# A change to a kernel

A Trainium2 kernel in raw Bass. Each change is traced through the code before it is run; then its result is given, and at the end why.

## The kernel

This version passes the check below. Parts that the changes do not touch are left out, as marked.

~~~python
from contextlib import ExitStack
import concourse.bass as bass
from concourse import mybir
F32 = mybir.dt.float32
F32R = mybir.dt.float32r
I32 = mybir.dt.int32
ALU = mybir.AluOpType
ACT = mybir.ActivationFunctionType
AXX = mybir.AxisListType.X
P = 128
EPS = 1e-5
LOG_EPS = 1e-8
# ... lines 13 to 15 left out
I, F, G, O = range(4)
def sync_names(nc, ctx, names):
    return {n: ctx.enter_context(nc.semaphore(n)) for n in names.split()}
def four_layers(nc, x_in, adj, adjT, Wg0, bg0, Wg1, bg1, WihT, WhhT, bihT, bhhT, WqkvT, Wo, W2, bias2,
                WlvT, a_col, WoutT, src_row, src_col, dst_row, dst_col, out):
    B = x_in.shape[0]
    T = C = P
    SKIPS = WihT.shape[1] // (4 * P)
    HEADS = a_col.shape[1]
    DH = C // HEADS
    E = src_row.shape[1]
# ... lines 27 to 29 left out
    with ExitStack() as ctx:
        def sb(name, shape, dt=F32):
            return ctx.enter_context(nc.sbuf_tensor(name, shape, dt))
        passed = ctx.enter_context(nc.semaphore("passed"))
        def wait_apart(eng, sem, value):
            eng.wait_ge(sem, value)
            eng.sem_inc(passed, 1)
        def scope():
            stack = ctx.enter_context(ExitStack())
            return stack, lambda name, shape, dt=F32: stack.enter_context(nc.sbuf_tensor(name, shape, dt))
        x = sb("x", [P, B, C])
        ps = ctx.enter_context(nc.psum_tensor("ps", [P, 8, 512], F32))
        ident = sb("ident", [P, P])
        ones = sb("ones", [P, P])
        w_g = sb("w_g", [P, 2, P])
        cut0 = sb("cut0", [P, P])
        add1 = sb("add1", [P, P])
        b_lstm = sb("b_lstm", [P, SKIPS * 4])
        adjT_sb = sb("adjT_sb", [P, P])
        m_qk = sb("m_qk", [P, P])
        w_vo = sb("w_vo", [P, P])
        adj_causal = sb("adj_causal", [P, P])
        adj_ul = sb("adj_ul", [P, 2, P])
# ... lines 53 to 59 stand in the diff
        hot_s = sb("hot_s", [P, E])
        hot_d = sb("hot_d", [P, E], F32R)
        hot_sd = sb("hot_sd", [P, E], F32R)
        hot_sT = sb("hot_sT", [P, EC, P])
        hot_dT = sb("hot_dT", [P, EC, P])
        same = sb("same", [P, EC, E])
        cut_f = sb("cut_f", [P, E])
        cut_b = sb("cut_b", [P, E])
        log_a = sb("log_a", [P, EC])
        half = sb("half", [P, NB])
        stats = sb("stats", [P, NB, 6])
        mv = sb("mv", [P, NB, 2])
        rstd = sb("rstd", [P, NB])
        shift = sb("shift", [P, NB])
        hn = sb("hn", [P, NB, C])
        def norm_stats(b0, k, n, done, slot=0):
            for j in range(k, k + n):
                nc.vector.bn_stats(stats[:, slot + j],
                                   x[:, bass.ds(b0 + j, 1), :].rearrange("p a c -> p (a c)")).then_inc(done, 1)
        def norm_aggr(k, n, done):
            for j in range(k, k + n):
                nc.vector.bn_aggr(mv[:, j], stats[:, j]).then_inc(done, 1)
        def norm_apply(b0, k, n, done, slot=0):
            for j in range(k, k + n):
                nc.vector.tensor_scalar(hn[:, slot + j], x[:, bass.ds(b0 + j, 1), :].rearrange("p a c -> p (a c)"),
                                        mv[:, slot + j, 0:1], rstd[:, slot + j:slot + j + 1], ALU.subtract,
                                        ALU.mult).then_inc(done, 1)
        GB = NB // 2
        A = [sync_names(nc, ctx, " ".join(f"{n}{g}" for n in
# ... lines 89 to 98 left out
            nc.gpsimd.tensor_scalar(r, mv[:, g * GB:(g + 1) * GB, 1], EPS, None, ALU.add).then_inc(sa(g, "a_var"), 1)
            pool.wait_ge(sa(g, "a_var"), i + 1)
            nc.gpsimd.tensor_tensor(r, r, half[:, 0:GB], ALU.pow).then_inc(sa(g, "a_rstd"), 1)
            sh = shift[:, g * GB:(g + 1) * GB]
            nc.gpsimd.tensor_scalar(sh, mv[:, g * GB:(g + 1) * GB, 0], -1.0, None, ALU.mult).then_inc(
                sa(g, "a_nmean"), 1)
            pool.wait_ge(sa(g, "a_rstd"), i + 1)
            pool.wait_ge(sa(g, "a_nmean"), i + 1)
            nc.gpsimd.tensor_tensor(sh, sh, r, ALU.mult).then_inc(sa(g, "a_shift"), 1)
        def relu_norm(act, i, g, k, n):
            if k == 0:
                act.wait_ge(sa(g, "a_shift"), i + 1)
            for j in range(g * GB + k, g * GB + k + n):
                nc.scalar.activation(hn[:, j], x[:, bass.ds(turn_start(i) + j, 1), :].rearrange("p a c -> p (a c)"),
                                     ACT.Relu, bias=shift[:, j:j + 1], scale=rstd[:, j:j + 1]).then_inc(
                                         sa(g, "a_hn"), 1)
        part0, tmp0 = scope()
        w_hi = tmp0("w_hi", [P, 2, SKIPS, 4, P], F32R)
# ... lines 117 to 122 stand in the diff
        b_ih = tmp("b_ih", [P, SKIPS * 4])
        b_hh = tmp("b_hh", [P, SKIPS * 4])
        adj_sb = tmp("adj_sb", [P, P])
        wqkvT = tmp("wqkvT", [P, 3, P])
        wo_sb = tmp("wo_sb", [P, P])
        adj_diag = tmp("adj_diag", [P, P])
        a_sb = tmp("a_sb", [P, HEADS])
        iota_e = tmp("iota_e", [P, E])
        ends_row = tmp("ends_row", [P, 2, E], I32)
        ends_rowf = tmp("ends_rowf", [P, 2, E])
        ends_col = tmp("ends_col", [P, 2, EC], I32)
        ends_colf = tmp("ends_colf", [P, EC, 2])
        key_row = tmp("key_row", [P, E])
        key_col = tmp("key_col", [P, EC])
        is_less = tmp("is_less", [P, E])
        rank = tmp("rank", [P, EC])
        perm = tmp("perm", [P, EC, E])
        rep = tmp("rep", [P, 2, EC, P])
        srt = tmp("srt", [P, 2, E])
        srt_col = tmp("srt_col", [P, EC, 2])
        picked = tmp("picked", [P, EC, P])
        S = sync_names(nc, ctx, "ld_e ld_x0 ld_lstm ld_w ld_x1 ld_x pool_made dve_made w_high w_low pool_link dve_link "
                                "act_link pe_srt pe_w pe_b0 pe_adj")
        with nc.Block() as block:
            @block.sync
            def _(sp):
                ends = ((ends_row[:, 0], src_row.to_broadcast([P, E])), (ends_row[:, 1], dst_row.to_broadcast([P, E])),
                        (ends_col[:, 0], src_col), (ends_col[:, 1], dst_col))
                for dst, s in ends:
                    sp.dma_start(dst, s).then_inc(S["ld_e"], 16)
                sp.dma_start(x[:, 0:NB, :], x_in[0:NB].rearrange("b t c -> t b c")).then_inc(S["ld_x0"], 16)
                for dst, s in ((w_raw[:, 0], WihT), (w_raw[:, 1], WhhT), (b_ih[:], bihT), (b_hh[:], bhhT)):
                    sp.dma_start(dst, s).then_inc(S["ld_lstm"], 16)
                for dst, s in ((adj_sb[:], adj), (adjT_sb[:], adjT), (w_g[:, 0], Wg0), (w_g[:, 1], Wg1),
# ... lines 157 to 163 stand in the diff
                    sp.dma_start(x[:, i * NB:(i + 1) * NB, :],
                                 x_in[i * NB:(i + 1) * NB].rearrange("b t c -> t b c")).then_inc(
                                     S["ld_x1" if i == 1 else "ld_x"], 16)
            n_e, n_lstm, n_w = 4 * 16, 4 * 16, 13 * 16
            w_all, hi_all, lo_all = ([w[:, a].rearrange(how) for a in range(2)] for w, how in (
                (w_raw, "p n -> p n"), (w_hi, "p s g h -> p (s g h)"), (w_lo, "p s g h -> p (s g h)")))
            @block.gpsimd
            def _(pool):
                n = [0]
                def link(ins):
                    n[0] += 1
                    ins.then_inc(S["pool_link"], 1)
                    pool.wait_ge(S["pool_link"], n[0])
                link(nc.gpsimd.iota(iota_e[:], pattern=[[1, E]], base=0, channel_multiplier=0,
                                    allow_small_or_imprecise_dtypes=True))
                link(nc.gpsimd.iota(iota_p[:], pattern=[[P, EC]], base=0, channel_multiplier=1,
                                    allow_small_or_imprecise_dtypes=True))
# ... lines 181 to 187 left out
                pool.wait_ge(S["ld_w"], n_w)
# ... lines 189 to 191 left out
                pool.wait_ge(S["w_high"], 2)
                nc.gpsimd.tensor_tensor(lo_all[1], w_all[1], hi_all[1].bitcast(F32), ALU.subtract).then_inc(
# ... lines 194 to 205 left out
            def _(dve):
                n = [0]
                def link(ins):
                    n[0] += 1
                    ins.then_inc(S["dve_link"], 1)
                    dve.wait_ge(S["dve_link"], n[0])
# ... lines 212 to 232 left out
                dve.wait_ge(S["pe_srt"], 1)
                link(nc.vector.tensor_copy(srt[:].rearrange("p k e -> p (k e)"), ps[:, 0, :]))
                link(nc.vector.tensor_copy(srt_col[:], ps[:, 1, 0:2 * EC].rearrange("p (c k) -> p c k", k=2)))
                link(nc.vector.tensor_scalar(hot_s[:], srt[:, 0], iota_p[:, 0:1], None, ALU.is_equal))
                link(nc.vector.tensor_scalar(hot_d[:], srt[:, 1], iota_p[:, 0:1], None, ALU.is_equal))
                link(nc.vector.tensor_tensor(hot_sd[:], hot_s[:], hot_d[:].bitcast(F32), ALU.add))
                nc.vector.memset(is_less[:, 0:1], 0.0).then_inc(S["dve_made"], 1)
                for c in range(EC):
                    link(nc.vector.tensor_scalar(hot_sT[:, c], iota_e[:, 0:P], srt_col[:, c, 0:1], None, ALU.is_equal))
                    link(nc.vector.tensor_scalar(hot_dT[:, c], iota_e[:, 0:P], srt_col[:, c, 1:2], None, ALU.is_equal))
                    link(nc.vector.tensor_scalar(same[:, c], srt[:, 0], srt_col[:, c, 0:1], None, ALU.is_equal))
                link(nc.vector.memset(cut_f[:, 0:1], CUT))
                link(nc.vector.memset(cut_b[:, E - 1:E], CUT))
                link(nc.vector.tensor_tensor(is_less[:, 1:E], srt[:, 0, 1:E], srt[:, 0, 0:E - 1], ALU.not_equal))
                link(nc.vector.tensor_scalar(cut_f[:, 1:E], is_less[:, 1:E], CUT, None, ALU.mult))
                link(nc.vector.tensor_copy(cut_b[:, 0:E - 1], cut_f[:, 1:E]))
                dve.wait_ge(S["ld_lstm"], n_lstm)
# ... lines 250 to 255 stand in the diff
                link(nc.vector.tensor_scalar(cut0[:], b0_part[:], -1.0, None, ALU.mult))
                link(nc.vector.tensor_copy(diag_bc[:], ps[:, 2, 0:P]))
                link(nc.vector.tensor_scalar(m_qk[:], ps[:, 3, 0:P], float(C) ** -0.5, None, ALU.mult))
                link(nc.vector.tensor_copy(w_vo[:], ps[:, 3, P:2 * P]))
                dve.wait_ge(S["pe_adj"], 1)
                link(nc.vector.tensor_tensor(picked[:], ps[:, 4, 0:EC * P].rearrange("p (c m) -> p c m", c=EC),
                                             hot_dT[:], ALU.mult))
                link(nc.vector.tensor_reduce(rank[:], picked[:], AXX, ALU.add))
                nc.vector.tensor_scalar(rank[:], rank[:], LOG_EPS, None, ALU.add).then_inc(S["dve_made"], 1)
                dve.wait_ge(S["pe_b0"], 1)
                link(nc.vector.tensor_tensor(add1[:], ps[:, 6, 0:P], b1_bc[:], ALU.add))
            @block.scalar
            def _(act):
                for g in range(2):
                    relu_norm(act, 0, g, 0, GB)
# ... lines 271 to 276 stand in the diff
            @block.tensor
            def _(pe):
                pe.wait_ge(S["dve_made"], 1)
                for k in range(2):
                    for c in range(EC):
                        nc.tensor.matmul(ps[:, 0, k * E:(k + 1) * E], rep[:, k, c], perm[:, c],
                                         start=(c == 0), stop=(c == EC - 1))
                for r in range(EC):
                    for c in range(EC):
                        ins = nc.tensor.matmul(ps[:, 1, 2 * r:2 * r + 2], perm[:, c, r * P:(r + 1) * P],
                                               ends_colf[:, c], start=(c == 0), stop=(c == EC - 1))
                ins.then_inc(S["pe_srt"], 1)
                pe.wait_ge(S["ld_w"], n_w)
                pe.wait_ge(S["pool_made"], 2)
                nc.tensor.matmul(ps[:, 2, 0:P], ones[:], adj_diag[:], start=True, stop=True)
                nc.tensor.matmul(ps[:, 5, 0:P], ones[:], adjT_sb[:], start=True, stop=True)
                nc.tensor.matmul(ps[:, 3, 0:P], wqkvT[:, 0], wqkvT[:, 1], start=True, stop=True)
# ... lines 294 to 303 left out
        CH = GB * T // 512
        CB = 512 // T
        hT = tmp0("hT", [P, 2, GB, T])
        u = tmp0("u", [P, 2, GB, C])
        H = tmp0("H", [P, 2, GB, T])
        H_hi = tmp0("H_hi", [P, 2, GB, T], F32R)
        H_lo = tmp0("H_lo", [P, 2, GB, T], F32R)
# ... lines 311 to 317 left out
        for p in range(1, SKIPS + 1):
            nb = min(GB, 512 // (T // p))
            for b0 in range(0, GB, nb):
                steps += [(p, j, j == p - 1, b0, nb, T // p) for j in range(p)]
# ... lines 322 to 352 left out
        def at(buf, p, j, b0, nb, w):
            return buf[:, b0:b0 + nb, j:j + p * (w - 1) + 1:p]
# ... lines 355 to 361 left out
        def flat(buf, nb, w):
            return buf[:, 0:nb * w].rearrange("p (b w) -> p b w", b=nb)
# ... lines 364 to 369 left out
        with nc.Block() as block:
            @block.gpsimd
            def _(pool):
                def item(i, g, n, more, _):
                    k = n - STEP
                    if 0 <= k < NS - 1 and inner[k]:
                        h32, h_hi, h_lo = hidden(k, g)
                        pool.wait_ge(sa(g, "a_h32"), i * (NS - 1) + k + 1)
                        nc.gpsimd.tensor_tensor(h_lo, h32, h_hi.bitcast(F32), ALU.subtract).then_inc(
# ... lines 379 to 383 left out
            def _(dve):
# ... lines 385 to 392 left out
                def item(i, g, n, more, before):
                    if n == W0:
                        for c in range(CH):
                            dve.wait_ge(sa(g, "a_w0p"), i * CH + c + 1)
                            nc.vector.tensor_tensor(
                                hT[:, g, c * CB:(c + 1) * CB], ps[:, 4 * g + 2 + c].rearrange("p (b t) -> p b t", b=CB),
                                cut0[:].unsqueeze(1).to_broadcast([P, CB, T]), ALU.max).then_inc(sa(g, "a_w0"), 1)
                    elif n == U1:
                        for c in range(CH):
                            dve.wait_ge(sa(g, "a_up"), i * CH + c + 1)
                            nc.vector.tensor_tensor(
                                u[:, g, c * CB:(c + 1) * CB], ps[:, 4 * g + 2 + c].rearrange("p (b c) -> p b c", b=CB),
                                add1[:].unsqueeze(1).to_broadcast([P, CB, C]), ALU.add).then_inc(sa(g, "a_u"), 1)
                        norm_piece(i + 1, g, n)
                    elif n == A1:
                        for c in range(CH):
                            dve.wait_ge(sa(g, "a_H"), i * CH + c + 1)
                            nc.vector.scalar_tensor_tensor(
                                H_lo[:, g, c * CB:(c + 1) * CB].rearrange("p b t -> p (b t)"), ps[:, 4 * g + c], 0.0,
                                H_hi[:, g, c * CB:(c + 1) * CB].rearrange("p b t -> p (b t)").bitcast(F32),
                                ALU.max, ALU.subtract).then_inc(sa(g, "a_Hlo"), 1)
                        norm_piece(i + 1, g, n)
                    elif n == OUT and before:
                        for c in range(CH):
                            dve.wait_ge(sa(g, "a_outp"), i * CH - CH + c + 1)
                            xs = x[:, bass.ds(i * NB - NB + g * GB + c * CB, CB), :]
                            nc.vector.tensor_tensor(xs, xs, ps[:, 4 * g + 2 + c].rearrange("p (b c) -> p b c", b=CB),
                                                    ALU.add).then_inc(sa(g, "a_out"), 1)
                    elif n >= STEP:
# ... lines 422 to 439 left out
                        if k < NS - 1:
                            nc.vector.tensor_tensor(h_hi, go, tc, ALU.mult).then_inc(sa(g, "a_hid"), 1)
                            nc.vector.tensor_tensor(h32, go, tc, ALU.mult).then_inc(sa(g, "a_h32"), 1)
                            if not inner[k]:
                                dve.wait_ge(sa(g, "a_h32"), i * (NS - 1) + k + 1)
                                nc.vector.tensor_tensor(_lo, h32, h_hi.bitcast(F32), ALU.subtract).then_inc(
# ... lines 446 to 450 left out
            def _(act):
                def item(i, g, n, more, _):
                    if n == A0:
                        for c in range(CH):
                            act.wait_ge(sa(g, "a_axp"), i * CH + c + 1)
                            nc.scalar.activation(u[:, g, c * CB:(c + 1) * CB],
                                                 ps[:, 4 * g + c].rearrange("p (b t) -> p b t", b=CB),
                                                 ACT.Copy).then_inc(sa(g, "a_ax"), 1)
                    elif n == A1:
                        for c in range(CH):
                            act.wait_ge(sa(g, "a_Hp"), i * CH + c + 1)
                            nc.scalar.activation(H_hi[:, g, c * CB:(c + 1) * CB],
                                                 ps[:, 4 * g + c].rearrange("p (b t) -> p b t", b=CB),
                                                 ACT.Relu).then_inc(sa(g, "a_H"), 1)
# ... lines 465 to 476 left out
                def cell_tanh(i, g, n, more, _):
# ... lines 478 to 488 left out
            def _(pe):
                def term(g, k, m, z, src, v_hi, v_lo, start, stop, half):
                    p, _, _, _, nb, w = steps[k]
                    dst = gate_bank(g, k, m)[:, 0:nb * w]
                    if half == 0:
                        nc.tensor.matmul(dst, w_hi[:, src, p - 1, z], v_hi, start=start, stop=False)
                        return nc.tensor.matmul(dst, w_lo[:, src, p - 1, z], v_hi, start=False, stop=False)
                    return nc.tensor.matmul(dst, w_hi[:, src, p - 1, z], v_lo, start=False, stop=stop)
# ... lines 497 to 505 left out
                def step(i, g, k):
                    p, j, last, b0, nb, w = steps[k]
                    gates = list(enumerate(gates_of[k]))
                    if k == 0:
                        pe.wait_ge(sa(g, "a_Hlo"), i * CH + CH)
                    if j == 0:
                        v = (at(H_hi[:, g], p, j, b0, nb, w), at(H_lo[:, g], p, j, b0, nb, w))
                        src = 0
                    else:
                        v = (hid_hi[:, g, 0:nb * w], hid_lo[:, g, 0:nb * w])
                        src = 1
                    if k > 0 and not apart[k]:
                        pe.wait_ge(sa(g, "a_hid"), i * NS + k)
                    for m, z in gates[:2]:
                        if apart[k] and gates_before[k] + m >= 4:
                            pe.wait_ge(sa(g, "a_gate"), i * TG + gates_before[k] + m - 3)
                        term(g, k, m, z, src, *v, j == 0, True, 0)
                    if k > 0 and not apart[k]:
                        pe.wait_ge(lo_sem(g, k - 1), lo_count(i, k - 1))
                        if apart[k - 1]:
                            pe.wait_ge(lo_sem(g, k - 2), lo_count(i, k - 2))
                    for m, z in gates[:2]:
                        term(g, k, m, z, src, *v, j == 0, True, 1).then_inc(sa(g, "a_gatep"), 1)
                    for m, z in gates[2:]:
                        if apart[k]:
                            pe.wait_ge(sa(g, "a_gate"), i * TG + gates_before[k] + m - 3)
                        term(g, k, m, z, src, *v, j == 0, True, 0)
                        term(g, k, m, z, src, *v, j == 0, True, 1).then_inc(sa(g, "a_gatep"), 1)
                def item(i, g, n, more, before):
                    if n == A0:
                        if before:
                            pe.wait_ge(sa(g, "a_gate"), i * TG)
                        for c in range(CH):
                            pe.wait_ge(sa(g, "a_hn"), i * GB + (c + 1) * CB)
                            for b in range(CB):
                                ins = nc.tensor.matmul(ps[:, 4 * g + c, b * T:(b + 1) * T],
                                                       hn[:, g * GB + c * CB + b], adjT_sb[:], start=True, stop=True)
                            ins.then_inc(sa(g, "a_axp"), 1)
                    elif n == OUT:
                        if before:
                            pe.wait_ge(sa(g, "a_hid"), i * NS)
                            for c in range(CH):
                                for b in range(CB):
                                    ins = nc.tensor.transpose(ps[:, 4 * g + 2 + c, b * T:(b + 1) * T],
# ... lines 550 to 559 left out
                    elif n == U1:
                        for c in range(CH):
                            pe.wait_ge(sa(g, "a_w0"), i * CH + c + 1)
                            for b in range(CB):
                                ins = nc.tensor.matmul(ps[:, 4 * g + 2 + c, b * C:(b + 1) * C],
                                                       hT[:, g, c * CB + b], w_g[:, 1], start=True, stop=True)
                            ins.then_inc(sa(g, "a_up"), 1)
                    elif n == A1:
                        for c in range(CH):
                            pe.wait_ge(sa(g, "a_u"), i * CH + c + 1)
                            for b in range(CB):
                                ins = nc.tensor.matmul(ps[:, 4 * g + c, b * T:(b + 1) * T], u[:, g, c * CB + b],
                                                       adjT_sb[:], start=True, stop=True)
                            ins.then_inc(sa(g, "a_Hp"), 1)
                    else:
                        step(i, g, n - STEP)
                interleave(pe, [(input_share, 0, 0), (input_share, 1, 1), (item, 0, 0), (item, 1, 1)])
        part0.close()
        part, tmp = scope()
        W1 = 4
        QB = NB // W1
        hT1 = tmp("hT1", [P, W1, QB, T])
        hmT = tmp("hmT", [P, W1, QB, T])
        val = tmp("val", [P, W1, QB, C])
        prob = tmp("prob", [P, W1, QB, T])
        probT = tmp("probT", [P, W1, QB, T])
# ... lines 586 to 588 left out
        S = sync_names(nc, ctx, "b_stats b_aggr b_var b_rstd b_hn b_hTp b_hT b_qp b_q b_vp b_v b_sp b_s b_max b_e b_pTp "
# ... lines 590 to 592 left out
        def pipeline(engine, stage):
            def turn(i, first, last):
                for step in range(W1):
                    for what, behind in BESIDE:
                        g = step - behind
# ... lines 598 to 605 left out
            for step in range(max(behind for _, behind in BESIDE)):
                for what, behind in BESIDE:
                    if behind > step:
                        stage(TURNS - 1, what, step - behind + W1, False, True)
# ... lines 610 to 612 left out
        def by4(ap, n=QB):
            return ap.rearrange("p (b t) -> p b t", b=n)
# ... lines 615 to 621 left out
        with nc.Block() as block:
            @block.gpsimd
            def _(pool):
                def stage(i, what, g, more, before):
# ... lines 626 to 629 left out
            def _(dve):
                def stage(i, what, g, more, before):
                    count = i * W1 + g + 1
                    if what == SCORE:
                        dve.wait_ge(S["b_sp"], count)
                        nc.vector.tensor_tensor(prob[:, g], by4(bank(SCORE, g)),
                                                adj_causal[:].unsqueeze(1).to_broadcast([P, QB, T]),
# ... lines 637 to 644 left out
                    elif what == OUT1:
# ... lines 646 to 650 left out
                        for b in range(QB):
                            xs = x[:, bass.ds(i * NB + g * QB + b, 1), :].rearrange("p a c -> p (a c)")
                            ins = nc.vector.scalar_tensor_tensor(xs, bank(OUT1, g)[:, b * C:(b + 1) * C],
# ... lines 654 to 662 left out
            def _(act):
                def copy(sem, count, dst, src, done, func=ACT.Copy):
                    act.wait_ge(sem, count)
                    nc.scalar.activation(dst, by4(src), func).then_inc(done, 1)
                def stage(i, what, g, more, before):
                    count = i * W1 + g + 1
                    if what == HT:
                        copy(S["b_hTp"], count, hT1[:, g], bank(HT, g), S["b_hT"], ACT.Relu)
# ... lines 671 to 685 left out
            def _(pe):
                def four(dst, product, done):
                    for b in range(QB):
                        ins = product(dst[:, b * T:(b + 1) * T], b)
                    ins.then_inc(done, 1)
                def stage(i, what, g, more, before):
                    count = i * W1 + g + 1
                    if what == HT:
                        if before:
                            pe.wait_ge(S["b_hn"], (count - W1) * QB)
                        four(bank(HT, g), lambda dst, b: nc.tensor.transpose(dst, hn[:, g * QB + b], ident[:]),
# ... lines 697 to 701 left out
                    elif what == VAL:
                        if before or g > 0:
                            pe.wait_ge(S["b_v"], count - 1)
                        four(bank(VAL, g), lambda dst, b: nc.tensor.matmul(dst, hT1[:, g, b], w_vo[:],
                                                                           start=True, stop=True), S["b_vp"])
                    elif what == SCORE:
# ... lines 708 to 710 left out
                        four(bank(SCORE, g), lambda dst, b: nc.tensor.matmul(dst, hmT[:, g, b], hT1[:, g, b],
                                                                             start=True, stop=True), S["b_sp"])
                    elif what == PT:
                        pe.wait_ge(S["b_e"], count)
                        four(bank(PT, g), lambda dst, b: nc.tensor.transpose(dst, prob[:, g, b], ident[:]),
                             S["b_pTp"])
                    elif what == OUT1:
# ... lines 718 to 721 left out
                        four(bank(OUT1, g), lambda dst, b: nc.tensor.matmul(dst, probT[:, g, b], val[:, g, b],
# ... lines 723 to 725 left out
        part, tmp = scope()
        hr = tmp("hr2", [P, NB, C])
        z0 = tmp("z0", [P, W1, QB, T])
        z12 = tmp("z12", [P, W1, QB, 2, T])
        xb = tmp("xb", [P, NB, C])
        S = sync_names(nc, ctx, "c_stats c_aggr c_var c_rstd c_hn c_hr c_xb c_zp c_z0 c_z12 c_op c_o")
# ... lines 732 to 745 left out
        with nc.Block() as block:
            @block.gpsimd
            def _(pool):
# ... lines 749 to 753 left out
                def spread(i, g, more, before):
                    if before:
                        pool.wait_ge(S["c_o"], i * W1 - W1 + g + 1)
                    nc.gpsimd.tensor_tensor(xb[:, g * QB:(g + 1) * QB], x[:, bass.ds(i * NB + g * QB, QB), :],
                                            bias2_bc[:].unsqueeze(1).to_broadcast([P, QB, C]),
                                            ALU.add).then_inc(S["c_xb"], 1)
                    if more:
                        group_rstd(pool, NORM2, i * W1 + g, g)
                def gather(i, g, more, before):
                    if more:
# ... lines 764 to 768 left out
            def _(dve):
                def spread(i, g, more, before):
                    dve.wait_ge(S["c_zp"], i * W1 + g + 1)
                    nc.vector.scalar_tensor_tensor(z0[:, g], by4(ps[:, 4 * (g % 2)]), 0.0,
                                                   diag_bc[:].unsqueeze(1).to_broadcast([P, QB, T]),
                                                   ALU.max, ALU.mult).then_inc(S["c_z0"], 1)
                    if more:
                        norm_stats((i + 1) * NB, g * QB, QB, S["c_stats"])
                def gather(i, g, more, before):
                    dve.wait_ge(S["c_xb"], i * W1 + g + 1)
                    dve.wait_ge(S["c_op"], i * W1 + g + 1)
                    nc.vector.tensor_tensor(x[:, bass.ds(i * NB + g * QB, QB), :], by4(ps[:, 4 * (g % 2) + 3]),
                                            xb[:, g * QB:(g + 1) * QB], ALU.add).then_inc(S["c_o"], 1)
                    if more:
                        dve.wait_ge(S["c_rstd"], i * W1 + g + 1)
                        norm_apply((i + 1) * NB, g * QB, QB, S["c_hn"])
                def aggr(i, g, more, before):
                    if more:
                        wait_apart(dve, S["c_stats"], i * NB + (g + 1) * QB)
                        norm_aggr(g * QB, QB, S["c_aggr"])
                def spread_and_aggr(i, g, more, before):
                    spread(i, g, more, before)
                    aggr(i, g, more, before)
                one_behind(dve, spread_and_aggr, gather)
            @block.scalar
            def _(act):
                with act.Fori(0, TURNS) as i:
                    for g in range(W1):
                        act.wait_ge(S["c_zp"], i * W1 + g + 1)
                        nc.scalar.activation(z12[:, g].rearrange("p b k t -> p (b k t)").rearrange(
                            "p (a n) -> p a n", a=2), ps[:, 4 * (g % 2) + 1:4 * (g % 2) + 3],
                                             ACT.Copy).then_inc(S["c_z12"], 1)
            @block.tensor
            def _(pe):
                def spread(i, g, more, before):
# ... lines 804 to 808 left out
                    for b in range(QB):
                        nc.tensor.transpose(ps[:, k, b * T:(b + 1) * T], hn[:, g * QB + b], ident[:])
                    for b in range(QB):
                        ins = nc.tensor.matmul(ps[:, k + 1 + b // 2, (b % 2) * 2 * T:(b % 2 + 1) * 2 * T],
                                               hr[:, g * QB + b], adj_ul[:].rearrange("p k t -> p (k t)"),
                                               start=True, stop=True)
                    ins.then_inc(S["c_zp"], 1)
                def gather(i, g, more, before):
                    k = 4 * (g % 2)
                    pe.wait_ge(S["c_z0"], i * W1 + g + 1)
                    pe.wait_ge(S["c_z12"], i * W1 + g + 1)
                    if before or g > 1:
                        pe.wait_ge(S["c_o"], i * W1 + g - 1)
                    for b in range(QB):
                        dst = ps[:, k + 3, b * C:(b + 1) * C]
                        nc.tensor.matmul(dst, z0[:, g, b], w2_sb[:, 0], start=True, stop=False)
                        nc.tensor.matmul(dst, z12[:, g, b, 0], w2_sb[:, 1], start=False, stop=False)
                        ins = nc.tensor.matmul(dst, z12[:, g, b, 1], w2_sb[:, 2], start=False, stop=True)
                    ins.then_inc(S["c_op"], 1)
                one_behind(pe, spread, gather)
        part.close()
# ... lines 830 to 846 stand in the diff
                step(1, True, 3)
                with engine.Fori(2, NG - 3) as n:
                    step(n, True, 3)
                for n in range(NG - 3, NG):
                    step(n, True, NG - 1 - n)
            @block.gpsimd
            def _(pool):
# ... lines 854 to 861 stand in the diff
                    pool.wait_ge(S["d_var"], n + 1)
                    nc.gpsimd.tensor_tensor(rstd[:, 0:QB], rstd[:, 0:QB], half[:, 0:QB], ALU.pow).then_inc(
                        S["d_rstd"], 1)
                    pool.wait_ge(S["d_nmean"], n + 1)
                    pool.wait_ge(S["d_rstd"], n + 1)
                    nc.gpsimd.tensor_tensor(shift[:, 0:QB], shift[:, 0:QB], rstd[:, 0:QB], ALU.mult).then_inc(
                        S["d_shift"], 1)
                scale_and_shift(0, False)
                with pool.Fori(1, NG) as n:
                    scale_and_shift(n, True)
            @block.vector
            def _(dve):
                def norm_sums(n, before=True):
                    norm_stats(n * QB, 0, QB, S["d_stats"])
                    wait_apart(dve, S["d_stats"], n * QB + QB)
                    if before:
                        wait_apart(dve, S["d_shift"], n)
                    norm_aggr(0, QB, S["d_aggr"])
                def normalise(n, before=True):
# ... lines 881 to 894 stand in the diff
                        norm_sums(n + 3)
                    if before:
                        add_log(n - 1)
                    for k in range(2):
                        dve.wait_ge(S["d_rl"], n * 2 + k + 1)
                        nc.vector.scalar_tensor_tensor(
                            lr[:, 2 * k:2 * k + 2].rearrange("p b e -> p (b e)"), ps[:, 3 + k], SLOPE, rl[:, k],
                            ALU.mult, ALU.add).then_inc(S["d_lr"], 1)
                def add_log(n):
                    dve.wait_ge(S["d_lgp"], n + 1)
                    nc.vector.tensor_tensor(lg[:, :, bass.ds(n * GH, GH)],
                                            ps[:, 5, 0:EC * GH].rearrange("p (c m) -> p c m", c=EC),
                                            log_a[:].unsqueeze(2).to_broadcast([P, EC, GH]), ALU.add).then_inc(
                                                S["d_lg"], 1)
# ... lines 909 to 914 stand in the diff
                add_log(NG - 1)
            @block.scalar
            def _(act):
                def relu_norm(n, before=True):
# ... lines 919 to 943 stand in the diff
                            act.wait_ge(S["d_lr"], n * 2)
# ... lines 945 to 958 stand in the diff
                def logits(n, before=True):
                    if before:
                        pe.wait_ge(S["d_lg"], n)
                    pe.wait_ge(S["d_lr"], n * 2 + 2)
                    for b in range(QB):
                        for c in range(EC):
                            col = c * GH + b * HEADS
# ... lines 966 to 984 stand in the diff
                    pe.wait_ge(S["d_xql"], n + 1)
                    for k in range(2):
                        for b in range(2):
                            dst = ps[:, 3 + k, b * E:(b + 1) * E]
                            nc.tensor.matmul(dst, xq_hi[:, 2 * k + b], hot_sd[:], start=True, stop=False)
                            ins = nc.tensor.matmul(dst, xq_lo[:, 2 * k + b], hot_sd[:], start=False, stop=True)
                        ins.then_inc(S["d_zp"], 1)
                transpose(0)
                steps_of(pe, step)
                logits(NG - 1)
        fwd = tmp("fwd", [P, BH, E])
        bwd = tmp("bwd", [P, BH, E])
        expT = tmp("expT", [P, BH, E])
        ex = tmp("ex", [P, EC, B * HEADS])
        att = tmp("att", [P, EC, B * HEADS])
        xv_hi = tmp("xv_hi", [P, QB * C], F32R)
        xv_lo = tmp("xv_lo", [P, QB * C], F32R)
        va = tmp("va", [P, EC, QB, C])
        y3 = tmp("y3", [P, QB, T])
        S = sync_names(nc, ctx, "e_lgTp e_fb e_m e_sub e_exp e_exTp e_ex e_denp e_inv e_att e_xvh e_xvl e_vp e_va "
                                "e_yp e_y e_op e_o e_st")
        with nc.Block() as block:
            @block.sync
            def _(sp):
                with sp.Fori(0, NG) as n:
                    sp.wait_ge(S["e_o"], n + 1)
                    sp.dma_start(out[bass.ds(n * QB, QB)].rearrange("b t c -> t b c"),
                                 x[:, bass.ds(n * QB, QB), :]).then_inc(S["e_st"], 16)
                sp.wait_ge(S["e_st"], 16 * NG)
            @block.gpsimd
            def _(pool):
                def low_values(n):
                    pool.wait_ge(S["e_xvh"], n + 1)
                    nc.gpsimd.tensor_tensor(xv_lo[:], xv[:, bass.ds(n * QB, QB), :].rearrange("p b c -> p (b c)"),
                                            xv_hi[:].bitcast(F32), ALU.subtract).then_inc(S["e_xvl"], 1)
# ... lines 1020 to 1022 left out
            def _(dve):
                for s in range(BH):
# ... lines 1025 to 1033 left out
                    nc.vector.tensor_tensor(bwd[:, s], src, fwd[:, s], ALU.subtract).then_inc(S["e_sub"], 1)
# ... lines 1035 to 1038 left out
                def attention(n):
                    cols = bass.ds(n * GH, GH)
# ... lines 1041 to 1044 left out
                def weigh(n):
                    dve.wait_ge(S["e_att"], n + 1)
                    for k in range(2):
                        for c in range(EC):
                            if k == 0:
                                dve.wait_ge(S["e_vp"], n * EC + c + 1)
                            nc.vector.tensor_tensor(
                                va[:, c, k * HB:(k + 1) * HB].rearrange("p b (h d) -> p (b h) d", h=HEADS),
                                ps[:, c, k * HB * C:(k + 1) * HB * C].rearrange("p (n d) -> p n d", d=DH),
                                att[:, c, bass.ds(n * GH + k * HB * HEADS, HB * HEADS)].unsqueeze(2).to_broadcast(
                                    [P, HB * HEADS, DH]),
                                ALU.mult).then_inc(S["e_va"], 1)
                def finish(n):
                    xs = x[:, bass.ds(n * QB, QB), :]
                    dve.wait_ge(S["e_op"], n + 1)
                    nc.vector.tensor_tensor(xs, xs, by4(ps[:, 7]), ALU.add).then_inc(S["e_o"], 1)
# ... lines 1061 to 1068 left out
            def _(act):
                def high_values(n, before):
# ... lines 1071 to 1073 left out
                    nc.scalar.activation(xv_hi[:], xv[:, bass.ds(n * QB, QB), :].rearrange("p b c -> p (b c)"),
                                         ACT.Copy).then_inc(S["e_xvh"], 1)
                def copy_y(n):
                    act.wait_ge(S["e_yp"], n + 1)
                    nc.scalar.activation(y3[:], by4(ps[:, 6]), ACT.Copy).then_inc(S["e_y"], 1)
# ... lines 1079 to 1089 left out
            def _(pe):
# ... lines 1091 to 1114 left out
                def aggregate(n):
                    for b in range(QB):
                        if b % HB == 0:
                            pe.wait_ge(S["e_va"], (2 * n + b // HB + 1) * EC)
                        for c in range(EC):
                            ins = nc.tensor.matmul(ps[:, 6, b * T:(b + 1) * T], va[:, c, b], hot_sT[:, c],
                                                   start=(c == 0), stop=(c == EC - 1))
                    ins.then_inc(S["e_yp"], 1)
                def project(n, before):
# ... lines 1124 to 1126 left out
                    for b in range(QB):
                        ins = nc.tensor.matmul(ps[:, 7, b * C:(b + 1) * C], y3[:, b], w_out[:], start=True, stop=True)
# ... lines 1129 to 1139 left out
def kernel(x, adj, L0_gnn_Wg0, L0_gnn_bg0, L0_gnn_Wg1, L0_gnn_bg1, L0_gnn_Wih, L0_gnn_Whh, L0_gnn_bih, L0_gnn_bhh,
# ... lines 1141 to 1149 left out
    laid = {
        "x_in": x, "adj": adj, "adjT": np.asarray(adj).T,
        "Wg0": L0_gnn_Wg0, "bg0": np.asarray(L0_gnn_bg0)[:, None],
        "Wg1": L0_gnn_Wg1, "bg1": np.asarray(L0_gnn_bg1)[None, :],
        "WihT": np.asarray(L0_gnn_Wih).reshape(skips * gates, hid).T,
        "WhhT": np.asarray(L0_gnn_Whh).reshape(skips * gates, hid).T,
        "bihT": np.asarray(L0_gnn_bih).reshape(-1, hid).T, "bhhT": np.asarray(L0_gnn_bhh).reshape(-1, hid).T,
        "WqkvT": np.asarray(L1_gnn_Wqkv).T, "Wo": L1_gnn_Wo,
        "W2": L2_gnn_W, "bias2": np.asarray(L2_gnn_bias)[None, :],
        "WlvT": np.concatenate([np.asarray(L3_gnn_W_lin).T, np.asarray(L3_gnn_W_val).T], axis=1),
        "a_col": a_rep, "WoutT": np.asarray(L3_gnn_W_out).T,
        "src_row": np.asarray(L3_gnn_src)[None, :], "src_col": np.asarray(L3_gnn_src).reshape(-1, 128).T,
        "dst_row": np.asarray(L3_gnn_dst)[None, :], "dst_col": np.asarray(L3_gnn_dst).reshape(-1, 128).T,
# ... lines 1163 to 1172 left out
~~~

## The check

Each version is built for the chip and then run in the instruction-level simulator with its race detector on. The run must end, and the outputs must be finite and agree with the reference within bounds. A version can fail by a data race, a semaphore race, a deadlock, NaN or inf, wrong values, a read of memory that it has not written, or a refusal by the build. The simulator fills memory that was never written with NaN and refuses most reads of bytes that still belong to an earlier tile.

## Change 1, to the kernel above

~~~diff
--- before.py
+++ after.py
@@ -53,7 +53,8 @@
         diag_bc = sb("diag_bc", [P, P])
         w2_sb = sb("w2_sb", [P, 3, P])
         bias2_bc = sb("bias2_bc", [P, P])
-        w_lv = sb("w_lv", [P, 2, P])
+        lv_hi = sb("lv_hi", [P, 2 * P], F32R)
+        lv_lo = sb("lv_lo", [P, 2 * P], F32R)
         w_out = sb("w_out", [P, P])
         a_blk = sb("a_blk", [P, HEADS])
         iota_p = sb("iota_p", [P, EC])
@@ -117,6 +118,7 @@
         w_lo = tmp0("w_lo", [P, 2, SKIPS, 4, P], F32R)
         part, tmp = scope()
         w_raw = tmp("w_raw", [P, 2, SKIPS * 4 * P])
+        w_lv = tmp("w_lv", [P, 2 * P])
         b0_col = tmp("b0_col", [P, 1])
         b1_bc = tmp("b1_bc", [P, P])
         b0_part = tmp("b0_part", [P, P])
@@ -157,7 +159,7 @@
                                (b0_col[:], bg0), (b1_bc[:], bg1.to_broadcast([P, P])), (a_sb[:], a_col),
                                (wqkvT[:], WqkvT.rearrange("(k d) c -> d k c", d=P)), (wo_sb[:], Wo),
                                (w2_sb[:], W2.rearrange("k f o -> f k o")),
-                               (w_lv[:].rearrange("p k c -> p (k c)"), WlvT), (w_out[:], WoutT),
+                               (w_lv[:], WlvT), (w_out[:], WoutT),
                                (bias2_bc[:], bias2.to_broadcast([P, P]))):
                     sp.dma_start(dst, s).then_inc(S["ld_w"], 16)
                 for i in range(1, TURNS):
@@ -250,6 +252,8 @@
                 link(nc.vector.tensor_tensor(b_lstm[:], b_ih[:], b_hh[:], ALU.add))
                 dve.wait_ge(S["w_high"], 1)
                 link(nc.vector.tensor_tensor(lo_all[0], w_all[0], hi_all[0].bitcast(F32), ALU.subtract))
+                dve.wait_ge(S["w_high"], 3)
+                link(nc.vector.tensor_tensor(lv_lo[:], w_lv[:], lv_hi[:].bitcast(F32), ALU.subtract))
                 dve.wait_ge(S["pe_w"], 1)
                 link(nc.vector.tensor_scalar(b0_part[:], ps[:, 5, 0:P], b0_col[:, 0:1], None, ALU.mult))
                 nc.vector.memset(is_less[:, 0:1], 0.0).then_inc(S["dve_made"], 1)
@@ -271,6 +275,8 @@
                 act.wait_ge(S["ld_lstm"], n_lstm)
                 for k in range(2):
                     nc.scalar.activation(hi_all[k], w_all[k], ACT.Copy).then_inc(S["w_high"], 1)
+                act.wait_ge(S["ld_w"], n_w)
+                nc.scalar.activation(lv_hi[:], w_lv[:], ACT.Copy).then_inc(S["w_high"], 1)
                 act.wait_ge(S["dve_made"], 4)
                 act.wait_ge(S["pool_made"], 2)
                 nc.scalar.activation(log_a[:], rank[:], ACT.Ln).then_inc(S["act_link"], 1)
@@ -830,17 +836,23 @@
         part, tmp = scope()
         NG = B // QB
         HB = QB // 2
+        NV = 1
         GH = QB * HEADS
         BH = B * HEADS // P
         xv = tmp("xv", [P, B, C])
-        hT3 = tmp("hT3", [P, QB, T])
+        hT_hi = tmp("hT_hi", [P, QB, T], F32R)
+        hT_lo = tmp("hT_lo", [P, QB, T], F32R)
         rl = tmp("rl", [P, 2, 512])
         xq_hi = tmp("xq_hi", [P, QB, C], F32R)
         xq_lo = tmp("xq_lo", [P, QB, C], F32R)
         lr = tmp("lr", [P, QB, E])
         lg = tmp("lg", [P, EC, B * HEADS])
-        S = sync_names(nc, ctx, "d_stats d_aggr d_var d_rstd d_nmean d_shift d_hns d_hnv d_hTp d_hT d_xqp d_xvp d_xqh d_xql "
+        S = sync_names(nc, ctx, "d_stats d_aggr d_var d_rstd d_nmean d_shift d_hns d_hnv d_hTp d_hTh d_hTl d_xp d_xqh d_xql "
                                 "d_xv d_zp d_rl d_lr d_lgp d_lg")
+        def part_of_x(k):
+            return ps[:, 1:3].rearrange("p a (b k c) -> p a b k c", b=2, k=2)[:, :, :, k]
+        def by22(buf):
+            return buf[:].rearrange("p (a b) c -> p a b c", a=2)
         with nc.Block() as block:
             def steps_of(engine, step):
                 step(0, False, 3)
@@ -854,8 +866,8 @@
                 def scale_and_shift(n, before):
                     wait_apart(pool, S["d_aggr"], n * QB + QB)
                     if before:
-                        wait_apart(pool, S["d_hns"], n * HB)
-                        wait_apart(pool, S["d_hnv"], n * HB)
+                        wait_apart(pool, S["d_hns"], n * (QB - NV))
+                        wait_apart(pool, S["d_hnv"], n * NV)
                     nc.gpsimd.tensor_scalar(rstd[:, 0:QB], mv[:, 0:QB, 1], EPS, None, ALU.add).then_inc(S["d_var"], 1)
                     nc.gpsimd.tensor_scalar(shift[:, 0:QB], mv[:, 0:QB, 0], -1.0, None, ALU.mult).then_inc(
                         S["d_nmean"], 1)
@@ -881,14 +893,20 @@
                     dve.wait_ge(S["d_shift"], n + 1)
                     if before:
                         dve.wait_ge(S["d_hTp"], n)
-                    for j in range(HB):
+                    for j in range(NV):
                         nc.vector.tensor_scalar(hn[:, j], x[:, bass.ds(n * QB + j, 1), :].rearrange("p a c -> p (a c)"),
                                                 rstd[:, j:j + 1], shift[:, j:j + 1], ALU.mult, ALU.add).then_inc(
                                                     S["d_hnv"], 1)
+                def low_hT(n):
+                    dve.wait_ge(S["d_hTh"], n + 1)
+                    nc.vector.scalar_tensor_tensor(hT_lo[:], by4(ps[:, 0]), 0.0, hT_hi[:].bitcast(F32),
+                                                   ALU.max, ALU.subtract).then_inc(S["d_hTl"], 1)
                 def step(n, before, more):
                     dve.wait_ge(S["d_xqh"], n + 1)
-                    nc.vector.tensor_tensor(xq_lo[:], by4(ps[:, 1]), xq_hi[:].bitcast(F32), ALU.subtract).then_inc(
-                        S["d_xql"], 1)
+                    nc.vector.tensor_tensor(by22(xq_lo), part_of_x(0), by22(xq_hi).bitcast(F32),
+                                            ALU.subtract).then_inc(S["d_xql"], 1)
+                    if more > 0:
+                        low_hT(n + 1)
                     if more > 1:
                         normalise(n + 2)
                     if more == 3:
@@ -909,6 +927,7 @@
                 norm_sums(0, before=False)
                 normalise(0, False)
                 norm_sums(1)
+                low_hT(0)
                 normalise(1)
                 norm_sums(2)
                 steps_of(dve, step)
@@ -919,25 +938,23 @@
                     act.wait_ge(S["d_shift"], n + 1)
                     if before:
                         act.wait_ge(S["d_hTp"], n)
-                    for j in range(HB, QB):
+                    for j in range(NV, QB):
                         nc.scalar.activation(hn[:, j], x[:, bass.ds(n * QB + j, 1), :].rearrange("p a c -> p (a c)"),
                                              ACT.Relu, bias=shift[:, j:j + 1], scale=rstd[:, j:j + 1]).then_inc(
                                                  S["d_hns"], 1)
-                def copy_hT(n, before=True):
+                def high_hT(n):
                     act.wait_ge(S["d_hTp"], n + 1)
-                    if before:
-                        act.wait_ge(S["d_xvp"], n)
-                    nc.scalar.activation(hT3[:], by4(ps[:, 0]), ACT.Relu).then_inc(S["d_hT"], 1)
+                    nc.scalar.activation(hT_hi[:], by4(ps[:, 0]), ACT.Relu).then_inc(S["d_hTh"], 1)
                 def step(n, before, more):
-                    act.wait_ge(S["d_xqp"], n + 1)
-                    nc.scalar.activation(xq_hi[:], by4(ps[:, 1]), ACT.Copy).then_inc(S["d_xqh"], 1)
+                    act.wait_ge(S["d_xp"], n + 1)
+                    nc.scalar.activation(by22(xq_hi), part_of_x(0), ACT.Copy).then_inc(S["d_xqh"], 1)
+                    if more > 0:
+                        high_hT(n + 1)
                     if more > 1:
                         relu_norm(n + 2)
-                    if more > 0:
-                        copy_hT(n + 1)
-                    act.wait_ge(S["d_xvp"], n + 1)
-                    nc.scalar.activation(xv[:, bass.ds(n * QB, QB), :], by4(ps[:, 2]), ACT.Copy).then_inc(
-                        S["d_xv"], 1)
+                    act.wait_ge(S["d_xql"], n + 1)
+                    nc.scalar.activation(xv[:, bass.ds(n * QB, QB), :].rearrange("p (k b) c -> p k b c", k=2),
+                                         part_of_x(1), ACT.Copy).then_inc(S["d_xv"], 1)
                     for k in range(2):
                         act.wait_ge(S["d_zp"], n * 2 + k + 1)
                         if k == 0 and before:
@@ -945,14 +962,14 @@
                         nc.scalar.activation(rl[:, k], ps[:, 3 + k], ACT.Relu, scale=1.0 - SLOPE).then_inc(
                             S["d_rl"], 1)
                 relu_norm(0, False)
-                copy_hT(0, False)
+                high_hT(0)
                 relu_norm(1)
                 steps_of(act, step)
             @block.tensor
             def _(pe):
                 def transpose(n):
-                    pe.wait_ge(S["d_hnv"], n * HB + HB)
-                    pe.wait_ge(S["d_hns"], n * HB + HB)
+                    pe.wait_ge(S["d_hnv"], (n + 1) * NV)
+                    pe.wait_ge(S["d_hns"], (n + 1) * (QB - NV))
                     for b in range(QB):
                         ins = nc.tensor.transpose(ps[:, 0, b * T:(b + 1) * T], hn[:, b], ident[:])
                     ins.then_inc(S["d_hTp"], 1)
@@ -966,19 +983,19 @@
                             ins = nc.tensor.matmul(ps[:, 5, col:col + HEADS], lr[:, b, c * P:(c + 1) * P], a_blk[:],
                                                    start=True, stop=True)
                     ins.then_inc(S["d_lgp"], 1)
-                def linear(k, done):
+                def step(n, before, more):
+                    pe.wait_ge(S["d_hTh"], n + 1)
+                    pe.wait_ge(S["d_hTl"], n + 1)
+                    if before:
+                        pe.wait_ge(S["d_xv"], n)
                     for b in range(QB):
-                        ins = nc.tensor.matmul(ps[:, 1 + k, b * C:(b + 1) * C], hT3[:, b], w_lv[:, k],
-                                               start=True, stop=True)
-                    ins.then_inc(done, 1)
-                def step(n, before, more):
-                    pe.wait_ge(S["d_hT"], n + 1)
-                    linear(0, S["d_xqp"])
+                        dst = ps[:, 1 + b // 2, (b % 2) * 2 * C:(b % 2 + 1) * 2 * C]
+                        nc.tensor.matmul(dst, hT_hi[:, b], lv_hi[:], start=True, stop=False)
+                        nc.tensor.matmul(dst, hT_hi[:, b], lv_lo[:], start=False, stop=False)
+                        ins = nc.tensor.matmul(dst, hT_lo[:, b], lv_hi[:], start=False, stop=True)
+                    ins.then_inc(S["d_xp"], 1)
                     if more > 0:
                         transpose(n + 1)
-                    if before:
-                        pe.wait_ge(S["d_xv"], n)
-                    linear(1, S["d_xvp"])
                     if before:
                         logits(n - 1, not (isinstance(n, int) and n == 1))
                     pe.wait_ge(S["d_xqh"], n + 1)
~~~

### Trace

1. The diff in order.
   - `w_lv` leaves the persistent buffers; `lv_hi` and `lv_lo` ([P, 256], F32R) enter them.
   - `w_lv` [P, 256] is now in the setup scope, and its DMA is rewritten.
   - DVE setup waits `w_high` 3 and writes `lv_lo`.
   - ACT setup waits `ld_w`, writes `lv_hi` and increments `w_high`.
   - Fourth layer: `hT3` becomes `hT_hi`/`hT_lo`, `NV = 1` is added, semaphores are renamed, and views `part_of_x` and `by22` appear.
   - Pool: counts `n*(QB-NV)` and `n*NV`.
   - DVE: `range(NV)`, `low_hT`, and `xq_lo` from banks 1 and 2.
   - ACT: `range(NV, QB)`, `high_hT`, reordered step, `xv` after `d_xql`.
   - PE: new transpose counts; one loop of three matmuls per b into banks 1 and 2.

2. Sizes. `by4` views a 512-column bank with n=QB blocks of 128, so QB=4, HB=2, and NV=1 gives one DVE slot and three ACT slots. Persistent growth is 1 KiB per partition, setup growth one more, and the fourth layer gains 2 KiB for the split hT. B and HEADS are not printed, so a total cannot be formed. Space is left as a residual risk.

3. Setup: does the third `w_high` increment disturb the older waits? ACT issues `hi_all[0]`, `hi_all[1]`, `lv_hi` in order, giving 1, 2, 3. Pool's wait for 2 still means both `hi_all` writes, because the Trainium skill (PSUM) describes the ScalarE queue as strict FIFO and all increments come from that one engine. DVE waits 1, then 3. `w_lv` has landed when DVE reads it, since ACT waited `ld_w` 13*16 before the third increment; the DMA list still has 13 entries. `lv_lo` is written under its own name after `lv_hi` is complete.

4. Setup: a cycle? ACT now waits `ld_w` before `dve_made` 4. The DMAs come from sync and need nothing from DVE or ACT. DVE waits `w_high` 3 before `pe_w`; ACT reaches 3 without `pe_w`. No cycle. PE consumes `lv_*` only in a later Block, and `part` holds only the raw copy by then.

5. Are the views right? `WlvT` is [lin | val], 256 columns. For b=3, `dst` is bank 2, columns 256 to 511. `part_of_x(0)` at a=1, b=1, k=0 is bank 2, columns 256 to 383: lin of batch 3. `by22(xq_hi)` a=1, b=1 is batch 3. `part_of_x(1)` gives columns 384 to 511, and the `xv` split "(k b)" with k=2 has the same order. The a and b steps in PSUM are 512 and 256 elements, and each later dim stays inside the partition. Each instruction has at most one PSUM tensor input. Outputs are in SBUF.

6. Matmul groups: with b=0 then b=1 in bank 1, b=1's `start=True` clears the bank's bits. The group for b=0 has already ended with its third matmul, so no partial sum is lost. Each `dst` is 256 columns, inside one bank. All operands are F32R, each produced by an instruction with F32R output. The dropped lo*lo term matches the split used for the LSTM weights in `term`.

7. Bank 0 and hT, n=0. PE transposes 0, `d_hTp`=1. ACT `high_hT(0)` gives `d_hTh`=1; DVE `low_hT(0)` waits for it, then gives `d_hTl`=1. The two reads of bank 0 are therefore ordered. PE step 0 waits both, multiplies, `d_xp`=1, then `transpose(1)` overwrites bank 0: both readers are finished.
   Can `high_hT(1)` overwrite `hT_hi` under a reader? ACT waited `d_xp` 1, which follows the matmuls, and these followed `d_hTl` 1. `low_hT(1)` waits `d_hTh` 2, which follows the same `d_xp`, so `hT_lo` is free too. Middle n=5: PE needs 6 and 6, `transpose(6)` follows, and `low_hT(6)` waits 7. The pattern holds.

8. Banks 1 and 2, three users. PE writes, then `d_xp` n+1. ACT reads lin and gives `d_xqh` n+1; DVE reads lin after it and gives `d_xql` n+1; ACT waits `d_xql` n+1 before reading val. Without that wait the two reads would share banks; the Trainium skill (PSUM) says two engines on one bank and quadrant collide even when both read. Here the wait separates them. PE's next write waits `d_xv` n+1, which follows both other reads. Between them ACT reads bank 0 in `high_hT(n+1)` while DVE may read banks 1 and 2: different banks. `low_hT(n+1)` on bank 0 may overlap ACT's val read, again in different banks, while PE is on banks 3 to 5.

9. `xq_hi`/`xq_lo` reuse: ACT rewrites `xq_hi` after `d_xp` n+1. PE's older hot_sd matmuls are earlier in its program, and matmuls complete in order as the Trainium skill (TensorE) states. The previous DVE read of `xq_hi` preceded `d_xql` n, hence `d_xv` n, which PE awaited. DVE writes `xq_lo` behind `d_xqh` n+1. All closed.

10. hn counts. First trip: DVE writes slot 0, `d_hnv`=1; ACT writes slots 1 to 3, `d_hns`=3; `transpose(0)` waits 1 and 3. Middle n=5: waits 6 and 18. Last n=NG-1: NG and 3*NG, all produced. Pool for n=1 waits 3 and 1, meaning batch 0's users of rstd and shift are done. Overwriting hn for n+2 waits `d_hTp` n+2 in both engines. The DVE slot lacks relu, but both halves apply it after the transpose (`ACT.Relu`, `ALU.max` with 0.0), so values agree.

11. Deadlock in the loop. Prologue: DVE `low_hT(0)` waits ACT's `high_hT(0)`, which needs `transpose(0)`, which needs hn 0 from `normalise(0)` and `relu_norm(0)`, both earlier. DVE issued `norm_sums(1)` before it, so Pool's second shift can complete; `relu_norm(1)` and `normalise(1)` follow.
   Step n: PE waits `d_xv` n, produced in ACT's step n-1 after DVE's first op of step n-1. After `d_xp`, PE goes to `transpose(n+1)`, whose hn was made in step n-1. `high_hT(n+1)` and `low_hT(n+1)` then run. `relu_norm(n+2)` needs shift n+3, from `norm_sums(n+2)` in DVE's step n-1. PE's `logits(n-1)` waits `d_lr` 2n, from DVE's step n-1, and `add_log(n-1)` comes after. At the tail, n=NG-2 has more=1: both hT halves and the transpose for NG-1 run. n=NG-1 has more=0 and skips all three on every engine. No cycle appears.

12. Semaphores: the fourth-layer list keeps 20 names, and `d_hT`, `d_xqp`, `d_xvp` have no remaining printed user. Each new one has one incrementing engine, so no wait can be met by another's increment.

13. Forecast. The riskiest new access is ACT reading the val columns of banks that DVE also reads; `act.wait_ge(S["d_xql"], n + 1)` closes it, and PE's `d_xv` wait closes the overwrite. No fault is found; the unformed space total and builder acceptance of the two-bank views remain as small risks. The version is expected to pass.

Verdict before the run: it passes the check (chance of passing: 85 in 100).

### Result

The version passed the check.

## Why change 1 passed

A near version failed with a data race:

~~~text
PsumBankConflict: PSUM bank conflict (core 0): Activation READ(ps) and the earlier DVE READ(ps) both use PSUM bank 1, partitions 0-31, and nothing orders them: the earlier instruction is DVE instruction #2247 and engine Activation is only synchronized with DVE instructions through #2238.
Prior Instruction I-6700 : DVE TensorTensor wait:S[d_xqh]>=1 out=[dt.float32r@xq_lo_set:[[512, 128], [1, 512]]] in=[dt.float32@ps_set+512:[[4096, 128], [256, 4], [1, 128]], dt.float32@xq_hi_set:[[512, 128], [1, 512]]] op=AluOpType.subtract  update:S[d_xql]++1
[cut]
~~~

From that version to this one:

~~~diff
--- before.py
+++ after.py
@@ -951,8 +951,9 @@
                     if more > 0:
                         high_hT(n + 1)
+                    if more > 1:
+                        relu_norm(n + 2)
+                    act.wait_ge(S["d_xql"], n + 1)
                     nc.scalar.activation(xv[:, bass.ds(n * QB, QB), :].rearrange("p (k b) c -> p k b c", k=2),
                                          part_of_x(1), ACT.Copy).then_inc(S["d_xv"], 1)
-                    if more > 1:
-                        relu_norm(n + 2)
                     for k in range(2):
                         act.wait_ge(S["d_zp"], n * 2 + k + 1)
~~~

The change puts both halves of the linear output in banks 1 and 2: each `dst` holds lin and val of one batch in adjacent 128-column blocks. DVE reads `part_of_x(0)` to make `xq_lo`, and ACT reads `part_of_x(1)` to fill `xv`. The columns are disjoint but the banks are the same. The deciding rule is in the Trainium skill (PSUM): two different engines on one bank and quadrant collide, reads against reads included.

The line that keeps it right is `act.wait_ge(S["d_xql"], n + 1)` before the `xv` copy. `d_xql` is incremented by DVE's `xq_lo` subtraction, so ACT starts only after that read.

The near version lacks this wait and runs the copy before `relu_norm(n + 2)`. Its message names I-6700, a DVE subtraction with `wait:S[d_xqh]>=1`, reading `ps_set+512` with `[256, 4], [1, 128]`: the lin columns of both banks on trip n=0. The unordered Activation read is likely the `xv` copy, since the message gives no instruction for it. ACT was synchronised with DVE only through #2238, short of #2247. The `relu_norm` move alone adds no wait on `d_xql`; the added wait orders the pair. The later overwrite by PE is held by `pe.wait_ge(S["d_xv"], n)`.

On a chip. No chip run of this version is shown, and a pass in the simulator leaves that open.

The trace in hindsight. The forecast was right. Step 8 decided it: it named the lin and val reads in shared banks, cited the read-against-read rule and closed the pair with the `d_xql` wait, which the near version's message confirms. Recounted: 13 setup DMAs, 20 semaphore names, hn waits 6 and 18 for n=5, and `logits(n-1)` on `d_lr` 2n. The pass settles the doubts left open in steps 2 and 13, the space total and the builder's acceptance of the two-bank views. Step 2 could form no total because B and HEADS are not printed.

To carry over. When a change packs two results into the same PSUM banks and different engines read them, check that a semaphore orders the two reads, even if their columns are disjoint.
